# A change to a kernel

A Trainium2 kernel in raw Bass. Each change is traced through the code before it is run; then its result is given, and at the end why.

## The inputs

From the reference program:

~~~python
kernel_name = 'mk_cond_seq_d2_seqx_r4_4bc551'
~~~

The reference program's inputs, by name, type and shape:

~~~text
x: float32 [2, 1024, 288]
cond_1152: float32 [2, 288]
L0_cond_W_qkv: float32 [288, 864]
L0_cond_b_qkv: float32 [864]
L0_cond_W_proj: float32 [288, 288]
L0_cond_b_proj: float32 [288]
L0_cond_W_fc1: float32 [288, 1152]
L0_cond_b_fc1: float32 [1152]
L0_cond_W_fc2: float32 [1152, 288]
L0_cond_b_fc2: float32 [288]
L0_cond_W_ada: float32 [288, 1728]
L0_cond_b_ada: float32 [1728]
L1_cond_qkv_w: float32 [288, 864]
L1_cond_qkv_b: float32 [864]
L1_cond_proj_w: float32 [288, 288]
L1_cond_proj_b: float32 [288]
L1_cond_fc1_w: float32 [288, 1152]
L1_cond_fc1_b: float32 [1152]
L1_cond_fc2_w: float32 [1152, 288]
L1_cond_fc2_b: float32 [288]
L1_cond_ada_w: float32 [288, 1728]
L1_cond_ada_b: float32 [1728]
~~~

## The kernel

This version passes the check below. Parts that the changes do not touch are left out, as marked.

~~~python
from contextlib import ExitStack
import concourse.bass as bass
from concourse import mybir
F32 = mybir.dt.float32
F16 = mybir.dt.float16
BF16 = mybir.dt.bfloat16
ALU = mybir.AluOpType
ACT = mybir.ActivationFunctionType
AX = mybir.AxisListType
P = 128
B, L, C = 2, 1024, 288
H, D = 16, 18
FF = 4 * C
NT = B * L // P
TB = L // P
KB = 2
R = C - KB * P
EPS = 1e-6
HS, WS = 16.0, 64.0
UN = 1.0 / (HS * WS)
HG = 4
NG = B * H // HG
PARTS = 6
MR = 96
MROWS = 3 * HG
SK = PARTS * D + MROWS
# ... lines 27 to 29 left out
VW = 32
NW_QKV, NW_FC1, NW_FC2 = 3 * C, FF, C
def hidden_blocks_kernel(nc, x, cond, qkv_w, qkv_b, proj_w, proj_b, fc1_w, fc1_b, fc2_w, fc2_b,
                         ada_w, ada_b, identity, ones_rows, lo_rows, max_rows, zeros, out):
    gelus = [ACT.Gelu_apprx_tanh, ACT.Gelu]
    with ExitStack() as ctx:
        def sb(name, shape, dt=F32):
            return ctx.enter_context(nc.sbuf_tensor(name, shape, dt))
        def sem(name):
            return ctx.enter_context(nc.semaphore(name))
# ... lines 40 to 42 left out
        stacks = sb("stacks", [P, 2, 2, HG, L], BF16)
        stage = sb("stage", [P, 2, TB, HG, SK], BF16)
# ... lines 45 to 47 left out
        w_qkv = sb("w_qkv", [P, 5, NW_QKV], F16)
# ... lines 49 to 51 left out
        w_raw = sb("w_raw", [P, FF])
        w_mask = sb("w_mask", [P, FF], F16)
        ada = sb("ada", [P, B, 6, C])
# ... lines 55 to 76 left out
        cond_t = sb("cond_t", [96, 3 * B])
        silu_t = sb("silu_t", [96, 3 * B])
# ... lines 79 to 88 left out
        free2 = stacks[:].rearrange("p a m h n -> p (a m h n)")
# ... lines 90 to 92 left out
        ada_next = v_sb[:].rearrange("p t h d -> p (t h d)")[:, 0:B * 6 * C].rearrange(
            "p (b s n) -> p b s n", b=B, s=6)
        free3 = qk_sb[:].rearrange("p t n -> p (t n)")
        ada_w_sb = free3[0:96, 0:3 * 6 * C].rearrange("p (k n) -> p k n", k=3)
        ada_b_sb = free3[:, 3 * 6 * C:4 * 6 * C]
        cond_bc = free3[0:96, 4 * 6 * C:4 * 6 * C + 6 * P].rearrange("p (k n) -> p k n", n=P)
        bn_first = free3[:, 4 * 6 * C + 6 * P:4 * 6 * C + 6 * P + 6 * NT].rearrange("p (t n) -> p t n", n=6)
        ps = ctx.enter_context(nc.psum_tensor("ps", [P, 8, 512], F32))
        def bank(i):
            return ps[:, i, :]
# ... lines 103 to 108 stand in the diff
        free4 = stage[:].rearrange("p m t h s -> p (m t h s)").bitcast(F32)
        free5 = v_group[:].rearrange("p u k h d -> p (u k h d)")
        qk_prod = free2[:, 0:2 * D * H * H].bitcast(F32)
        qk_pair = free2[:, 2 * D * H * H:3 * D * H * H].bitcast(F32)
        ev_low = free4[:, 0:H // 2 * C]
        ev_high = [free4[:, H // 2 * C:H // 2 * C + H // 4 * C],
                   free5[:, 0:H // 4 * C]]
        head_s = free5[:, H // 4 * C:H // 4 * C + H * H].rearrange("p (h k) -> p h k", h=H)
        head_e = [o_cols[:, i, 0:H * H].rearrange("p (h k) -> p h k", h=H) for i in range(2)]
        head_max = o_cols[:, 0, H * H:H * H + H]
        head_sum = [o_cols[:, 0, H * H + H * (i + 1):H * H + H * (i + 2)] for i in range(2)]
        head_rec = [o_cols[:, 1, H * H + H * i:H * H + H * (i + 1)] for i in range(2)]
        turned_out = nc.dram_tensor("turned_out", (B, H, L, D), F32, kind="Internal").ap()
        qk_mult, qk_paired, qk_summed = sem("qk_mult"), sem("qk_paired"), sem("qk_summed")
        head_top, head_sub, head_exp = sem("head_top"), sem("head_sub"), sem("head_exp")
        head_total, head_inv = sem("head_total"), sem("head_inv")
# ... lines 125 to 132 stand in the diff
                                                      sem("rstd_ready"))
        xn_done = [sem(f"xn_done{i}") for i in range(3)]
        h_ready = [sem(f"h_ready{i}") for i in range(3)]
        hi_ready = [sem(f"hi_ready{i}") for i in range(3)]
        lo_ready = [sem(f"lo_ready{i}") for i in range(3)]
        turned = [sem(f"turned{i}") for i in range(3)]
# ... lines 139 to 145 stand in the diff
        scores_ready, probs_ready, pv_done = sem("scores_ready"), sem("probs_ready"), sem("pv_done")
        o_copied, o_turned, recip_done, o_ready = (sem("o_copied"), sem("o_turned"), sem("recip_done"),
                                                   sem("o_ready"))
        proj_mm, proj_y, x_mid = sem("proj_mm"), sem("proj_y"), sem("x_mid")
        fc1_mm, g_ready, g_hi, g_split = sem("fc1_mm"), sem("g_ready"), sem("g_hi"), sem("g_split")
        fc2_mm, fc2_y, fc2_g, x_new = sem("fc2_mm"), sem("fc2_y"), sem("fc2_g"), sem("x_new")
        out_done = sem("out_done")
        N_CONST = 8
        CONSTS = 16 * 4
        FULL, MIXED = 1, 6
        def weight_jobs(l):
            jobs = []
            for w, b, dst, n, done in ((qkv_w[l], qkv_b[l], w_qkv, NW_QKV, (qkv_mm, NT * l)),
                                       (proj_w[l], proj_b[l], w_proj, C, (proj_mm, NT * l)),
                                       (fc1_w[l], fc1_b[l], w_fc1, NW_FC1, (fc1_mm, 4 * FT * l))):
                for k in range(KB):
                    jobs.append(([(slice(0, P), w[k * P:(k + 1) * P, :])], n, dst[:, k, :], dst[:, KB + k, :], done))
                src = [(slice(R * i, R * i + R), w[KB * P:C, :]) for i in range(3)]
                src += [(slice(3 * R + i, 3 * R + i + 1), b.rearrange("(a n) -> a n", a=1)) for i in range(2)]
                src += [(slice(3 * R + 2, P), zeros[0:R - 2, 0:n])]
                jobs.append((src, n, dst[:, 4, :], None, done))
            fc2_v = fc2_w[l].rearrange("(f p) n -> p f n", p=P)
            for f0, f1 in ((0, 4), (4, 8), (8, 9)):
                n = (f1 - f0) * C
                jobs.append(([(slice(0, P), fc2_v[:, f0:f1, :])], n,
                             w_fc2[:, 0, f0:f1, :].rearrange("p f n -> p (f n)"),
                             w_fc2[:, 1, f0:f1, :].rearrange("p f n -> p (f n)"), (fc2_mm, NT * l)))
            return jobs
        JOBS = [weight_jobs(l) for l in range(2)]
        NJ = len(JOBS[0])
        QKV_JOBS, PROJ_JOBS, FC1_JOBS = 3, 6, 9
        ACT_JOBS = [(0, i) for i in range(QKV_JOBS)] + [(1, i) for i in range(QKV_JOBS, NJ)]
        LAG = 6
        FIRST, LAST = 8, NT
        PEELED = [n for n in range(NT + LAG + 1) if n < FIRST or n >= LAST]
        JOB_AT = {PEELED[i + 1]: QKV_JOBS + i for i in range(NJ - QKV_JOBS)}
# ... lines 182 to 190 stand in the diff
        FIRST_SIDE, END_SIDE, M_SLOT = 1, SLOTS - 2, SLOTS - 2
        side = []
        for j in range(HG):
            for i in range(2 * TB):
                if i in (4, 8) and j + 1 < HG:
                    side.append(("T", i // 4 - 1, j + 1))
                side.append(("S", j, i // 2, i % 2))
        cut = [len(side) * n // (END_SIDE - FIRST_SIDE) for n in range(END_SIDE - FIRST_SIDE + 1)]
        def slot_side(n):
            if n == 0:
                return [("T", 0, 0), ("T", 1, 0)], [], []
            if n == M_SLOT:
                return [], [], [("M",)]
            if n > M_SLOT:
                return [], [], []
            steps = side[cut[n - FIRST_SIDE]:cut[n - FIRST_SIDE + 1]]
# ... lines 207 to 212 stand in the diff
        NT_STEPS = 2 * HG
        NS_STEPS = 2 * TB * HG
        O_SLOTS = (SLOTS // QC + 1, 1)
        block = ctx.enter_context(nc.Block())
        @block.sync
        def _(sp):
            def load_ada(l):
                if l:
                    sp.wait_ge(part_step, 2 * PSTEPS * NG * l)
# ... lines 222 to 249 stand in the diff
            load_weights(0, 1, NJ)
            load_ada(1)
            load_weights(1, 0, QKV_JOBS)
            load_weights(1, QKV_JOBS, QKV_JOBS + 1)
            sp.wait_ge(fc2_y, NT)
            sp.dma_start(fc2_bias[:], fc2_b[1].rearrange("(a n) -> a n", a=1).to_broadcast([P, C])
                         ).then_inc(fc2_bias_in, 16)
            load_weights(1, QKV_JOBS + 1, NJ)
            for b in range(B):
                for t in range(TB):
                    sp.wait_ge(head_o, TB * b + t + 1)
                    sp.dma_start(turned_out[b, :, t * P:(t + 1) * P, :].rearrange("h p d -> p h d"),
                                 v_sb[:, TB * b + t, :, 0:D]).then_inc(o_stored, 16)
                sp.wait_ge(o_stored, 16 * TB * (b + 1))
                rows = turned_out[b].rearrange("h (a r) d -> (h a) (r d)", r=H).rearrange(
                    "(t p) (h d) -> p t h d", p=P, h=H)
                for t in range(TB):
                    sp.dma_start(v_sb[:, TB * b + t, :, 0:D], rows[:, t]).then_inc(o_loaded, 16)
            o_v = out.rearrange("b (t p) n -> p (b t) n", p=P)
            for c in range(4):
                sp.wait_ge(x_new, NT + 4 * c + 4)
                sp.dma_start(o_v[:, 4 * c:4 * c + 4, :], x_sb[:, 4 * c:4 * c + 4, :]).then_inc(out_done, 16)
            sp.wait_ge(out_done, 64)
        @block.gpsimd
        def _(pool):
            steps = [0]
            def chain(ins):
                steps[0] += 1
                ins.then_inc(w_step, 1)
                pool.wait_ge(w_step, steps[0])
# ... lines 280 to 286 stand in the diff
                    chain(nc.gpsimd.tensor_copy(dst_hi, w_raw[:, 0:n]))
                    if dst_lo is None:
                        chain(nc.gpsimd.tensor_scalar(w_mask[:, 0:n], dst_hi, lo_row[:, 0:1], None, ALU.mult))
                        last = nc.gpsimd.tensor_tensor(dst_hi, w_raw[:, 0:n], w_mask[:, 0:n], ALU.subtract)
                    else:
                        last = nc.gpsimd.tensor_tensor(dst_lo, w_raw[:, 0:n], dst_hi, ALU.subtract)
                    last.then_inc(w_ready, 1)
            def finish_weights(l, i):
# ... lines 295 to 303 stand in the diff
                    t = s - 6
                    pool.wait_ge(ev_mult, t + 1)
                    for i in range(2):
                        low = ev_low[:, H // 4 * C * i:H // 4 * C * (i + 1)]
                        nc.gpsimd.tensor_tensor(low, low, ev_high[i], ALU.add).then_inc(ev_paired, 1)
                if not isinstance(s, int) or s < NT:
                    pool.wait_ge(hi_ready[0], NT + s + 1)
                    nc.gpsimd.tensor_tensor(hs[u][:, 1, :], hn[u], hs[u][:, 0, :], ALU.subtract
                                            ).then_inc(lo_ready[0], 1)
                if not isinstance(s, int) or 0 <= s - 3 < NT:
# ... lines 314 to 318 left out
                    nc.gpsimd.tensor_tensor(qk_pair, qk_prod[:, 0:half], qk_prod[:, half:2 * half], ALU.add
# ... lines 320 to 324 left out
            def cut_parts(src, m, order, n):
                st = stage[:, m].rearrange("p t h s -> p (t h) s")
                src4 = src.rearrange("p t (h d) -> p t h d", d=D)
# ... lines 328 to 331 left out
                first = [order.index(i) for i in (1, 2, 3)]
# ... lines 333 to 336 left out
                nc.gpsimd.tensor_tensor(rs4, src4, z4, ALU.add).then_inc(part_step, 1)
                pool.wait_ge(part_step, PSTEPS * n + 1)
                nc.gpsimd.tensor_tensor(at(first[0]), rs, z3, ALU.add).then_inc(part_step, 1)
                pool.wait_ge(part_step, PSTEPS * n + 2)
                nc.gpsimd.tensor_tensor(rs, rs, at(first[0]), ALU.subtract).then_inc(part_step, 1)
                pool.wait_ge(part_step, PSTEPS * n + 3)
                nc.gpsimd.tensor_tensor(at(first[1]), rs, z3, ALU.add).then_inc(part_step, 1)
                pool.wait_ge(part_step, PSTEPS * n + 4)
                last = nc.gpsimd.tensor_tensor(at(first[2]), rs, at(first[1]), ALU.subtract)
                for part in range(PARTS):
# ... lines 347 to 350 left out
                    for lo, hi in pieces:
                        zeros_in = zero_col[:].unsqueeze(1).to_broadcast([P, TB * HG, hi - lo])
                        last = nc.gpsimd.tensor_tensor(at(part, lo, hi), at(f, lo, hi), zeros_in, ALU.add)
                last.then_inc(part_step, 1)
            def add_projection(l, t):
                pool.wait_ge(proj_y, NT * l + t + 1)
                nc.gpsimd.tensor_tensor(x_sb[:, t, :], x_sb[:, t, :], y_sb[:, t % 2, :], ALU.add
# ... lines 358 to 360 left out
            def group_parts(l, p, u, first_round):
# ... lines 362 to 366 left out
                else:
                    pool.wait_ge(stack_turned, NT_STEPS * n)
                for m, order in ((0, (1, 1, 2, 1, 3, 2)), (1, (1, 2, 1, 3, 1, 2))):
                    cols = bass.ds(p * (HG * D) + (1 - m) * C, HG * D)
                    cut_parts(qk_sb[:, TB * u:TB * (u + 1), cols], m, order, 2 * n + m)
                if first_round:
                    pool.wait_ge(v_ready, NT * l + TB * (u + 1))
                else:
                    pool.wait_ge(pv_done, SLOTS * (n - 1))
                nc.gpsimd.tensor_tensor(v_group[:, u, :, :, 0:D + 1],
                                        v_sb[:, TB * u:TB * (u + 1), bass.ds(p * HG, HG), :],
                                        zero_col[:].unsqueeze(1).unsqueeze(1).to_broadcast([P, TB, HG, D + 1]),
                                        ALU.add).then_inc(vg_ready, 1)
            chain(nc.gpsimd.memset(power[:], -0.5))
            chain(nc.gpsimd.memset(zero_col[:], 0.0))
# ... lines 382 to 385 left out
            for i in range(QKV_JOBS):
                finish_weights(0, i)
            for l in range(2):
                if l == 0:
# ... lines 390 to 394 left out
                    split_weights(0, QKV_JOBS, NJ)
# ... lines 396 to 421 left out
                if l == 0:
                    split_weights(1, 0, QKV_JOBS)
                def add_mlp(t):
# ... lines 425 to 429 left out
                    nc.gpsimd.tensor_tensor(x_sb[:, t, :], x_sb[:, t, :], y_sb[:, t % 2, :],
                                            ALU.add).then_inc(x_new, 1)
# ... lines 432 to 439 left out
        def _(dve):
# ... lines 441 to 453 left out
            def statistics(t, n):
# ... lines 455 to 459 left out
                nc.vector.tensor_tensor(mean_var[:, t, :], mv[:, 0, :], eps_pair[:], ALU.add
                                        ).then_inc(stat_ready, 1)
            def normalise(ph, t, u, n, k, b, s):
                nc.vector.scalar_tensor_tensor(xn[u], x_sb[:, t, :], mean_var[:, t, 0:1], ada[:, b, s + 1, :],
                                               ALU.subtract, ALU.mult).then_inc(xn_done[ph], 1)
                dve.wait_ge(rstd_ready, k + 1)
                dve.wait_ge(xn_done[ph], n + 1)
                nc.vector.scalar_tensor_tensor(hn[u], xn[u], rstd[:, bass.ds(t, 1)], ada[:, b, s, :],
                                               ALU.mult, ALU.add).then_inc(h_ready[ph], 1)
            def low_part(ph, i, n):
                dve.wait_ge(hi_ready[ph], n + 1)
                nc.vector.tensor_tensor(hs4[i][:, 1, :], hn[i % 2], hs4[i][:, 0, :], ALU.subtract
                                        ).then_inc(lo_ready[ph], 1)
            def add_ada_bias(l):
                dst = ada_next if l else ada
                dve.wait_ge(ada_in, 32 * (l + 1))
                for i in range(4 * B):
                    b, q = divmod(i, 4)
# ... lines 478 to 484 stand in the diff
                if l:
                    dve.wait_ge(x_new, NT)
                dve.wait_ge(ada_sum, 4 * B * (l + 1))
                nc.vector.tensor_scalar(ada[:, :, 0:4:3, :], src[:, :, 0:4:3, :], HS, None, ALU.mult)
                last = nc.vector.tensor_scalar(ada[:, :, 1:5:3, :], src[:, :, 1:5:3, :], 1.0, HS,
                                               ALU.add, ALU.mult)
                if l:
                    last = nc.vector.tensor_copy(ada[:, :, 2:6:3, :], src[:, :, 2:6:3, :])
                last.then_inc(ada_ready, 1)
# ... lines 494 to 497 left out
            def reduce_scores(g, k, bk):
                j, i = divmod(k, 2 * TB)
                dve.wait_ge(max_mm, NS_STEPS * g + k + 1)
                nc.vector.reduce_max(row_max[:, j, i // 2, i % 2:i % 2 + 1], bank(bk), AX.X
                                     ).then_inc(max_done, 1)
            def split_maxima(g):
# ... lines 504 to 512 left out
                nc.vector.tensor_tensor(rest, neg, at[:, :, :, 0], ALU.subtract).then_inc(split_done, 1)
# ... lines 514 to 516 left out
                nc.vector.tensor_tensor(at[:, :, :, 2], rest, at[:, :, :, 1], ALU.subtract
                                        ).then_inc(parts_ready, 1)
            def place_maxima(g, par, bk):
                dve.wait_ge(max_turned, g + 1)
                for j in range(HG):
                    nc.vector.tensor_copy(stacks[MR:MR + MROWS, par, 1, j, :],
                                          bank16(bk, BF16)[MR:MR + MROWS, :]).then_inc(max_row, 1)
            def normalise_o(g, p, u, c, bk):
                o = bank(bk).rearrange("p (k d) -> p k d", d=VW)
                dve.wait_ge(o_turned, QC * g + c + 1)
                nc.vector.reciprocal(o_recip[:, c].unsqueeze(2), o[:, :, D:D + 1]).then_inc(recip_done, 1)
                dve.wait_ge(recip_done, QC * g + c + 1)
                t0, n = TB * u + TB // QC * c, TB // QC
                nc.vector.tensor_tensor(
                    v_sb[:, t0:t0 + n, bass.ds(p * HG, HG), 0:D],
                    o[:, :, 0:D].rearrange("p (t h) d -> p t h d", h=HG),
                    o_recip[:, c].rearrange("p (t h) -> p t h", h=HG).unsqueeze(3).to_broadcast([P, n, HG, D]),
# ... lines 534 to 544 stand in the diff
                        if done == NS_STEPS:
                            split_maxima(g)
                    elif step[0] == "M":
                        place_maxima(g, par, side_bank(bk))
                    bk += 1
                return bk, done
            def attention_half(l, p, u, bk, with_side, first):
                g, done = NG * l + 2 * p + u, 0
                for n in range(SLOTS):
                    if n == O_SLOTS[0]:
                        normalise_o(g, p, u, 0, side_bank(bk))
                        bk += 1
                    if n == O_SLOTS[1] and not first:
                        normalise_o(g - 1, p if u else p - 1, 1 - u, 1, side_bank(bk))
# ... lines 559 to 562 left out
            def attention():
                bk, done = 0, 0
                for n in range(SLOTS):
# ... lines 566 to 573 left out
                normalise_o(NG - 1, HG - 1, 1, 1, side_bank(bk))
            def take_projection(l, t, u, peeled):
# ... lines 576 to 579 left out
                nc.vector.scalar_tensor_tensor(y_sb[:, u, :], bank(2 + u)[:, 0:C], UN, ada[:, t // TB, 2, :],
                                               ALU.mult, ALU.mult).then_inc(proj_y, 1)
            def proj_low(l, t, u):
                dve.wait_ge(hi_ready[1], NT * l + t + 1)
                nc.vector.scalar_tensor_tensor(hs[u][:, 1, :].rearrange("p (h d) -> p h d", d=D),
                                               v_sb[:, t, :, 0:D], HS,
                                               hs[u][:, 0, :].rearrange("p (h d) -> p h d", d=D),
                                               ALU.mult, ALU.subtract).then_inc(lo_ready[1], 1)
            def proj_step(l, s, u):
# ... lines 589 to 602 left out
                if inside(5):
                    nc.vector.bn_aggr(mv[:, 0, :], bn[:, 0, :]).then_inc(stat_agg, 1)
                    dve.wait_ge(stat_agg, n + 1)
                    nc.vector.tensor_tensor(mean_var[:, s - 5, :], mv[:, 0, :], eps_pair[:], ALU.add
# ... lines 607 to 609 left out
            def mlp_chunk(l, c, last):
                for f in range(FT):
                    n = FT * (4 * l + c) + f
                    if not last and f % 2 == 0:
# ... lines 614 to 619 left out
                    nc.vector.scalar_tensor_tensor(gs[:, f, 1, :], g_sb[f % 2], HS, gs[:, f, 0, :],
                                                   ALU.mult, ALU.subtract).then_inc(g_split, 1)
                for i in range(4 + 2):
                    if i < 4:
# ... lines 624 to 627 left out
                        nc.vector.scalar_tensor_tensor(y_sb[:, i % 2, :], bank(4 + i % 2)[:, 0:C], UN,
                                                       fc2_bias[:], ALU.mult, ALU.add).then_inc(fc2_y, 1)
# ... lines 630 to 642 left out
            def subtract_maxima(t):
                sums = bank(6)[:, 0:H * H].rearrange("p (h k) -> p h k", h=H)
# ... lines 645 to 649 left out
                nc.vector.tensor_tensor(head_s, sums, head_max.unsqueeze(2).to_broadcast([P, H, H]),
                                        ALU.subtract).then_inc(head_sub, 1)
            def weigh_v(t, u):
# ... lines 653 to 655 left out
                nc.vector.tensor_reduce(head_sum[u], head_e[u], AX.X, ALU.add).then_inc(head_total, 1)
                def part(dst, k0, k1):
                    n = k1 - k0
                    return nc.vector.tensor_tensor(
                        dst.rearrange("p (k h d) -> p k h d", k=n, h=H),
# ... lines 661 to 671 left out
            def normalise_heads(t, u):
                dve.wait_ge(head_inv, t + 1)
                dve.wait_ge(ev_summed, t + 1)
                nc.vector.tensor_tensor(v_sb[:, t, :, 0:D], bank(7)[:, 0:C].rearrange("p (h d) -> p h d", d=D),
# ... lines 676 to 684 left out
                    multiply_qk(s - 3)
                if inside(4):
                    subtract_maxima(s - 4)
                if inside(5):
                    weigh_v(s - 5, 1 - u)
                if inside(6):
                    normalise_heads(s - 6, u)
            def spread_cond():
                nc.vector.tensor_copy(cond_bc, silu_t[:].unsqueeze(2).to_broadcast([96, 3 * B, P])
# ... lines 694 to 700 stand in the diff
            for t in range(NT):
                nc.vector.bn_aggr(mean_var[:, t, :], bn_first[:, t, :]).then_inc(stat_agg, 1)
            dve.wait_ge(stat_agg, NT)
            nc.vector.tensor_scalar(mean_var[:, :, 1:2], mean_var[:, :, 1:2], EPS, None, ALU.add
                                    ).then_inc(stat_ready, NT)
            add_ada_bias(0)
            for l in range(2):
                scale_ada(l)
                if l == 0:
# ... lines 710 to 741 left out
                        i = (0, 1, None, 2, 3)[t - NT]
                        mlp_normalise(l, i, i)
                dve.wait_ge(fc2_bias_in, 16 * (l + 1))
                low_part(2, 3, NT * l + 3)
                mlp_chunk(l, 0, False)
                if l == 0:
                    add_ada_bias(1)
                with dve.Fori(1, 3) as c:
                    mlp_chunk(l, c, False)
# ... lines 751 to 757 stand in the diff
                src, n, dst_hi, dst_lo, (done, count) = JOBS[l][i]
                def chain(ins):
# ... lines 760 to 770 stand in the diff
                def inside(lag):
                    return not isinstance(s, int) or 0 <= s - lag < NT
                if inside(0):
                    high_part(0, u, NT + s, 2)
                if inside(2):
                    take_qkv(1, s - 2, u)
                if inside(0):
                    take_hT(0, u, NT + s, hT[u])
                if inside(4):
# ... lines 780 to 786 left out
            for i in range(QKV_JOBS):
                scale_weights(0, i)
            def high_part(ph, i, n, gap):
# ... lines 790 to 792 left out
                nc.scalar.activation(hs4[i][:, 0, :], hn[i % 2], ACT.Copy).then_inc(hi_ready[ph], 1)
            def take_hT(ph, u, n, dst):
                act.wait_ge(turned[ph], n + 1)
                nc.scalar.activation(dst, bank16(u, F16)[:, 0:5 * P].rearrange("p (k n) -> p k n", k=5),
                                     ACT.Copy).then_inc(hT_ready[ph], 1)
            def take_qkv(l, t, u):
                act.wait_ge(qkv_mm, NT * l + t + 1)
                nc.scalar.activation(qk_sb[:, t, 0:C], bank(2 + 2 * u)[:, 0:C], ACT.Copy, scale=UN * D ** -0.5)
                k = ps[:, 2 + 2 * u:4 + 2 * u, :].rearrange("p b n -> p (b n)")[:, C:C + 2 * (512 - C)]
                nc.scalar.activation(qk_sb[:, t, C:2 * C].rearrange("p (x n) -> p x n", x=2),
                                     k.rearrange("p (x n) -> p x n", x=2)[:, :, 0:C // 2], ACT.Copy, scale=UN
                                     ).then_inc(qk_ready, 1)
                nc.scalar.activation(v_sb[:, t, :, 0:D], bank(3 + 2 * u)[:, C // 2:HALF].rearrange(
                    "p (h d) -> p h d", d=D), ACT.Copy, scale=UN).then_inc(v_ready, 1)
            def qkv_tile(l, t, u, peeled):
                high_part(0, u, NT * l + t, 0 if peeled and l == 0 else 2)
                if not peeled:
                    take_qkv(l, t - 2, u)
                take_hT(0, u, NT * l + t, hT[u])
# ... lines 812 to 822 stand in the diff
                return bk, k
            def exponents(g, n, first, u_first, after_first):
                s = SLOTS * g + n
                if not first:
                    act.wait_ge(pv_done, s - 1)
                for pair in range(2):
                    if pair and n == KT:
                        copy_o(g, 0, u_first)
                    if pair and n == 0 and not u_first:
# ... lines 832 to 837 left out
            def copy_o(g, c, first):
                act.wait_ge(pv_done, SLOTS * g + KT * (c + 1))
                if not first:
                    act.wait_ge(o_turned, QC * (g - 1) + c + 1)
                nc.scalar.activation(o_cols[:, c, :], bank(6), ACT.Copy).then_inc(o_copied, 1)
            def attention_half(l, p, u, bk, with_side, first):
                g, k = NG * l + 2 * p + u, 0
                for n in range(SLOTS):
# ... lines 846 to 851 left out
            def attention():
                bk, k = 0, 0
                for n in range(SLOTS):
# ... lines 855 to 863 left out
            def proj_step(l, s, u):
                if not isinstance(s, int) or s < NT:
                    if not isinstance(s, int) or l or s > 1:
                        act.wait_ge(turned[1], NT * l + s - 1)
                    nc.scalar.activation(hs[u][:, 0, :].rearrange("p (h d) -> p h d", d=D), v_sb[:, s, :, 0:D],
                                         ACT.Copy, scale=HS).then_inc(hi_ready[1], 1)
                if not isinstance(s, int) or s:
                    take_hT(1, 1 - u, NT * l + s - 1, hT[1 - u])
            def mlp_chunk(l, c, last):
                t1 = 4 * (c + 1)
                for f in range(FT):
# ... lines 875 to 878 left out
                    nc.scalar.activation(g_sb[f % 2], bank(2 + f % 2), gelus[l], scale=UN).then_inc(g_ready, 1)
# ... lines 880 to 882 left out
                    nc.scalar.activation(gs[:, f, 0, :], g_sb[f % 2], ACT.Copy, scale=HS).then_inc(g_hi, 1)
                    if not last and f % 2 == 1:
                        high_part(2, f // 2, NT * l + t1 + f // 2, 4)
                if not last:
# ... lines 887 to 932 left out
        def _(pe):
            def turn(ph, u, n, first, parts=None, banks=2):
# ... lines 935 to 937 left out
                at = bank16(u, F16)
# ... lines 939 to 943 left out
                for i, part in enumerate((both[:, 0, KB * P:C], both[:, 1, KB * P:C], both[:, 0, KB * P:C],
                                          ones_blk[:])):
                    mm = nc.tensor.transpose(at[R * i:R * (i + 1), 4 * P:5 * P], part, ident16[:])
                mm.then_inc(turned[ph], 1)
            PRODUCTS = [(0, 0), (2, 0), (0, 2), (1, 1), (3, 1), (1, 3), (4, 4)]
            def qkv_mms(l, t, u, first):
# ... lines 950 to 953 left out
                for i, (a, w) in enumerate(PRODUCTS):
                    for o in range(2):
                        mm = nc.tensor.matmul(bank(2 + 2 * u + o)[:, 0:HALF], hT[u][:, a, :],
                                              w_qkv[:, w, o * HALF:(o + 1) * HALF],
                                              start=(i == 0), stop=(i == len(PRODUCTS) - 1))
                mm.then_inc(qkv_mm, 1)
            def head_step(s, u):
# ... lines 961 to 964 left out
                if inside(6):
# ... lines 966 to 968 left out
                    for k in range(H // 2):
                        if k % (H // 4) == 0:
                            pe.wait_ge(ev_paired, 2 * t + 1 + k // (H // 4))
                        mm = nc.tensor.matmul(bank(7)[:, 0:C], ident[:], ev_low[:, k * C:(k + 1) * C],
                                              start=(k == 0), stop=(k == H // 2 - 1))
                    mm.then_inc(ev_summed, 1)
                if inside(0):
                    turn(0, u, NT + s, isinstance(s, int) and s < 2)
                if inside(3):
                    t = s - 3
                    if not isinstance(s, int) or t:
                        pe.wait_ge(head_sub, t)
                    pe.wait_ge(qk_paired, t + 1)
                    for d in range(D // 2):
# ... lines 983 to 988 stand in the diff
                if step[0] == "T":
                    _, m, j = step
                    k = count["T"]
                    if k == 0:
                        pe.wait_ge(part_step, 2 * PSTEPS * (g + 1))
                    for t in range(TB):
                        mm = nc.tensor.transpose(bank16(bk, BF16)[0:SK, t * P:(t + 1) * P],
# ... lines 996 to 1012 stand in the diff
                    count["S"] += 1
                    return max_done, NS_STEPS * g + k + 1
                pe.wait_ge(parts_ready, g + 1)
                for t in range(TB):
                    mm = nc.tensor.transpose(bank16(bk, BF16)[MR:MR + MROWS, t * P:(t + 1) * P],
                                             max_parts[:, t, :], identb[:])
                mm.then_inc(max_turned, 1)
                return max_row, HG * (g + 1)
            def scores(g, u, n, pair, first):
                c, kt = divmod(n, KT)
                s = SLOTS * g + n
# ... lines 1024 to 1027 left out
                for j in (2 * pair, 2 * pair + 1):
                    mm = nc.tensor.matmul(bank(2 + j), stacks[0:SK, u, 0, j, kt * P:(kt + 1) * P],
                                          stacks[0:SK, u, 1, j, c * 512:(c + 1) * 512], start=True, stop=True)
                mm.then_inc(scores_ready, 1)
            def weigh(g, u, n, first):
                c, kt = divmod(n, KT)
                pe.wait_ge(probs_ready, 2 * (SLOTS * g + n) + 2)
# ... lines 1035 to 1038 left out
                for j in range(HG):
                    mm = nc.tensor.matmul(bank(6)[VW * j:VW * (j + 1), :], v_group[:, u, kt, j, :],
                                          probs[:, n % 2, j, :], start=(kt == 0), stop=(kt == KT - 1))
                mm.then_inc(pv_done, 1)
            def turn_o(g, c, bk, freed):
# ... lines 1044 to 1046 left out
                for q in range(TB // QC):
                    mm = nc.tensor.transpose(bank(bk)[:, q * P:(q + 1) * P], o_cols[:, c, q * P:(q + 1) * P],
                                             ident[:])
                mm.then_inc(o_turned, 1)
                return o_ready, QC * g + c + 1
            def attention_half(l, p, u, bk, recent, with_side, last, first):
                g, count = NG * l + 2 * p + u, {"T": 0, "S": 0}
                def side(steps, bk):
                    for step in steps:
                        freed = side_step(g + 1, 1 - u, step, count, side_bank(bk), recent.pop(0))
# ... lines 1057 to 1059 left out
                for n in range(SLOTS):
                    before, between, after = slot_side(n) if with_side else ([], [], [])
                    if n == O_SLOTS[0]:
                        recent.append(turn_o(g, 0, side_bank(bk), recent.pop(0)))
                        bk += 1
                    if n == O_SLOTS[1] and not first:
                        recent.append(turn_o(g - 1, 1, side_bank(bk), recent.pop(0)))
                        bk += 1
                    bk = side(before, bk)
                    if n < SLOTS - 1:
# ... lines 1070 to 1074 left out
                    else:
                        if not last:
                            scores(g + 1, 1 - u, 0, 0, False)
                        weigh(g, u, n, first)
                        if not last:
                            scores(g + 1, 1 - u, 0, 1, False)
                return bk
            def attention():
                bk, count = 0, {"T": 0, "S": 0}
                recent = [(hT_ready[0], NT - 1), (hT_ready[0], NT), (ada_sum, 4 * B)]
                for n in range(SLOTS):
                    for step in steps_of(n):
                        recent.append(side_step(0, 0, step, count, side_bank(bk), recent.pop(0)))
# ... lines 1088 to 1103 left out
                turn_o(NG - 1, 1, side_bank(bk), recent.pop(0))
            def proj_mms(l, t, u, first):
# ... lines 1106 to 1109 left out
                for i, (a, w) in enumerate(PRODUCTS):
                    mm = nc.tensor.matmul(bank(2 + u)[:, 0:C], hT[u][:, a, :], w_proj[:, w, :],
                                          start=(i == 0), stop=(i == len(PRODUCTS) - 1))
                mm.then_inc(proj_mm, 1)
            def proj_step(l, s, u):
                if not isinstance(s, int) or s > 1:
                    proj_mms(l, s - 2, u, isinstance(s, int) and s < 4)
                turn(1, u, NT * l + s, isinstance(s, int) and s < 2)
            def mlp_chunk(l, c, last):
                pe.wait_ge(hT_ready[2], NT * l + 4 * (c + 1))
                for f in range(FT):
# ... lines 1121 to 1123 left out
                    for i, (a, w) in enumerate(PRODUCTS):
                        mm = nc.tensor.matmul(bank(2 + f % 2), w_fc1[:, w, f * P:(f + 1) * P], h2T[:, a, :],
                                              start=(i == 0), stop=(i == len(PRODUCTS) - 1))
                    mm.then_inc(fc1_mm, 1)
                if not last:
                    for i in range(4):
                        turn(2, MLP_BANKS[i], NT * l + 4 * (c + 1) + i, False, hs4[i], 4)
                pe.wait_ge(g_split, FT * (4 * l + c + 1))
                for i in range(4):
# ... lines 1133 to 1135 left out
                    for f in range(FT):
                        for a, w in ((0, 0), (1, 0), (0, 1)):
                            mm = nc.tensor.matmul(bank(4 + i % 2)[:, 0:C], gs[:, f, a, i * P:(i + 1) * P],
                                                  w_fc2[:, w, f, :], start=(f == 0 and (a, w) == (0, 0)),
                                                  stop=(f == FT - 1 and (a, w) == (0, 1)))
                    mm.then_inc(fc2_mm, 1)
            def conditioning(l):
                pe.wait_ge(cond_ready, l + 1)
                pe.wait_ge(ada_in, 32 * (l + 1))
                if l:
# ... lines 1146 to 1155 stand in the diff
            pe.wait_ge(const_ready, 1)
            conditioning(0)
            for l in range(2):
# ... lines 1159 to 1164 stand in the diff
                    qkv_mms(l, 0, 0, True)
                    turn(0, 0, 2, False)
                    qkv_mms(l, 1, 1, True)
                    turn(0, 1, 3, False)
                    with pe.Fori(2, TB) as i:
                        for u in range(2):
                            qkv_mms(l, 2 * i + u - 2, u, False)
                            turn(0, u, 2 * i + u, False)
                    for u in range(2):
                        qkv_mms(l, NT - 2 + u, u, False)
                    attention()
                else:
                    pe.wait_ge(w_ready, NJ + QKV_JOBS)
# ... lines 1178 to 1182 left out
                    for s in range(LAST, NT + LAG + 1):
                        head_step(s, s % 2)
                        for n in early_proj(s):
                            if n == 0:
                                pe.wait_ge(w_ready, NJ + PROJ_JOBS)
# ... lines 1188 to 1198 left out
                for i in range(4):
                    turn(2, MLP_BANKS[i], NT * l + i, l == 0, hs4[i], 4)
                pe.wait_ge(w_ready, NJ * (l + 1))
                mlp_chunk(l, 0, False)
                if l == 0:
                    conditioning(1)
                    pe.wait_ge(ada_sum, 4 * B * 2)
# ... lines 1206 to 1213 left out
def kernel(**inputs):
# ... lines 1215 to 1238 left out
    out = nc.dram_tensor("out_0", (B, L, C), F32, kind="ExternalOutput").ap()
# ... lines 1240 to 1242 left out
~~~

## The check

Each version is built for the chip and then run in the instruction-level simulator with its race detector on. The run must end, and the outputs must be finite and agree with the reference within bounds. A version can fail by a data race, a semaphore race, a deadlock, NaN or inf, wrong values, a read of memory that it has not written, or a refusal by the build. The simulator fills memory that was never written with NaN and refuses most reads of bytes that still belong to an earlier tile.

## Change 1, to the kernel above

~~~diff
--- before.py
+++ after.py
@@ -103,6 +103,8 @@
         HALF = 3 * C // 2
         def bank16(i, dt):
             return ps[:, i, :].bitcast(dt)
+        def ada_bank(l, i):
+            return 6 + i % 2 if l else i
         MLP_BANKS = (0, 1, 6, 7)
         def side_bank(i):
             return (0, 1, 7)[i % 3]
@@ -125,8 +127,9 @@
         ev_mult, ev_paired, ev_summed, head_o = sem("ev_mult"), sem("ev_paired"), sem("ev_summed"), sem("head_o")
         o_stored, o_loaded = sem("o_stored"), sem("o_loaded")
         const_in, const_ready = sem("const_in"), sem("const_ready")
-        x_in, ada_in, fc2_bias_in = sem("x_in"), sem("ada_in"), sem("fc2_bias_in")
+        x_in, cond_in, ada_in, fc2_bias_in = sem("x_in"), sem("cond_in"), sem("ada_in"), sem("fc2_bias_in")
         w_in, w_ready, w_step, w_scaled = sem("w_in"), sem("w_ready"), sem("w_step"), sem("w_scaled")
+        w_first = [sem(f"w_first{i}") for i in range(3)]
         silu_ready, cond_ready = sem("silu_ready"), sem("cond_ready")
         ada_mm, ada_sum, ada_ready = sem("ada_mm"), sem("ada_sum"), sem("ada_ready")
         stat_raw, stat_agg, stat_ready, rstd_ready = (sem("stat_raw"), sem("stat_agg"), sem("stat_ready"),
@@ -139,7 +142,7 @@
         hT_ready = [sem(f"hT_ready{i}") for i in range(3)]
         qkv_mm, qk_ready, v_ready = sem("qkv_mm"), sem("qk_ready"), sem("v_ready")
         part_step, vg_ready = sem("part_step"), sem("vg_ready")
-        stack_turned, stack_ready, stack_first = sem("stack_turned"), sem("stack_ready"), sem("stack_first")
+        stack_turned, stack_by_act, stack_by_dve = sem("stack_turned"), sem("stack_by_act"), sem("stack_by_dve")
         max_mm, max_done, neg_done, split_done = (sem("max_mm"), sem("max_done"), sem("neg_done"),
                                                   sem("split_done"))
         parts_ready, max_turned, max_row = sem("parts_ready"), sem("max_turned"), sem("max_row")
@@ -182,9 +185,15 @@
         def early_proj(s):
             first = NT + 2
             return (2 * (s - first), 2 * (s - first) + 1) if first <= s < first + TB // 2 else ()
+        def raw(l, i):
+            if (l, i) in ACT_JOBS[1:QKV_JOBS]:
+                return stacks[:].rearrange("p a m h n -> p (a m h n)").bitcast(F32)[:, NW_QKV * (i - 1):NW_QKV * i]
+            return w_raw[:, 0:JOBS[l][i][1]]
         def loaded(l, i):
-            jobs = (JOBS[0] + JOBS[1])[0:NJ * l + i + 1]
-            return 16 * sum(len(job[0]) for job in jobs)
+            if (l, i) in ACT_JOBS[0:QKV_JOBS]:
+                return w_first[i], 16 * len(JOBS[l][i][0])
+            jobs = (JOBS[0] + JOBS[1])[QKV_JOBS:NJ * l + i + 1]
+            return w_in, 16 * sum(len(job[0]) for job in jobs)
         def scaled(l, i):
             return sum(2 + (JOBS[a][b][3] is None) for a, b in ACT_JOBS[0:ACT_JOBS.index((l, i)) + 1])
         SLOTS = 2 * KT
@@ -207,6 +216,8 @@
             between, after = (len(steps) + 1) // 4, len(steps) // 2
             before = len(steps) - between - after
             return steps[:before], steps[before:before + between], steps[before + between:]
+        BY_DVE = [(0, 0), (1, 0), (0, 1), (1, 1)]
+        TURNS = [step[1:] for n in range(SLOTS) for step in sum(slot_side(n), []) if step[0] == "T"]
         def steps_of(n):
             return sum(slot_side(n), [])
         PSTEPS = 5
@@ -222,28 +233,27 @@
                 sp.dma_start(ada_w_sb, ada_w[l].rearrange("(k p) n -> p k n", p=96)).then_inc(ada_in, 16)
                 sp.dma_start(ada_b_sb, ada_b[l].rearrange("(a n) -> a n", a=1).to_broadcast([P, 6 * C])
                              ).then_inc(ada_in, 16)
+            with nc.allow_non_contiguous_dma(reason="576 numbers"):
+                for b in range(B):
+                    sp.dma_start(cond_t[:].rearrange("p (k b) -> p k b", b=B)[:, :, b],
+                                 cond[b].rearrange("(k p) -> p k", p=96)).then_inc(cond_in, 16)
             sp.dma_start(ident[:], identity).then_inc(const_in, 16)
             sp.dma_start(ones_raw[:], ones_rows).then_inc(const_in, 16)
             sp.dma_start(max_raw[:], max_rows).then_inc(const_in, 16)
             sp.dma_start(lo_row[:], lo_rows).then_inc(const_in, 16)
-            with nc.allow_non_contiguous_dma(reason="576 numbers"):
-                for b in range(B):
-                    sp.dma_start(cond_t[:].rearrange("p (k b) -> p k b", b=B)[:, :, b],
-                                 cond[b].rearrange("(k p) -> p k", p=96)).then_inc(x_in, 16)
             load_ada(0)
             x_v = x.rearrange("b (t p) n -> p (b t) n", p=P)
             for q in range(4):
                 sp.dma_start(x_sb[:, 4 * q:4 * q + 4, :], x_v[:, 4 * q:4 * q + 4, :]).then_inc(x_in, 16)
             def load_weights(l, lo, hi):
                 for i in range(lo, hi):
-                    if NJ * l + i:
+                    if NJ * l + i >= QKV_JOBS:
                         sp.wait_ge(w_ready, NJ * l + i)
                     for rows, src in JOBS[l][i][0]:
-                        n = JOBS[l][i][1]
-                        dst = w_raw[rows, 0:n]
+                        dst = raw(l, i)[rows, :]
                         if len(src.shape) == 3:
                             dst = dst.rearrange("p (f n) -> p f n", n=C)
-                        sp.dma_start(dst, src).then_inc(w_in, 16)
+                        sp.dma_start(dst, src).then_inc(loaded(l, i)[0], 16)
             load_weights(0, 0, 1)
             sp.dma_start(fc2_bias[:], fc2_b[0].rearrange("(a n) -> a n", a=1).to_broadcast([P, C])
                          ).then_inc(fc2_bias_in, 16)
@@ -280,7 +290,7 @@
             def split_weights(l, first, end):
                 for i in range(first, end):
                     src, n, dst_hi, dst_lo, (done, count) = JOBS[l][i]
-                    pool.wait_ge(w_in, loaded(l, i))
+                    pool.wait_ge(*loaded(l, i))
                     if l:
                         pool.wait_ge(done, count)
                     chain(nc.gpsimd.tensor_scalar(w_raw[:, 0:n], w_raw[:, 0:n], WS, None, ALU.mult))
@@ -295,9 +305,9 @@
                 _, n, dst_hi, dst_lo, _ = JOBS[l][i]
                 pool.wait_ge(w_scaled, scaled(l, i))
                 if dst_lo is None:
-                    last = nc.gpsimd.tensor_tensor(dst_hi, w_raw[:, 0:n], w_mask[:, 0:n], ALU.subtract)
+                    last = nc.gpsimd.tensor_tensor(dst_hi, raw(l, i), w_mask[:, 0:n], ALU.subtract)
                 else:
-                    last = nc.gpsimd.tensor_tensor(dst_lo, w_raw[:, 0:n], dst_hi, ALU.subtract)
+                    last = nc.gpsimd.tensor_tensor(dst_lo, raw(l, i), dst_hi, ALU.subtract)
                 last.then_inc(w_ready, 1)
             def head_step(s, u):
                 if not isinstance(s, int) or 0 <= s - 6 < NT:
@@ -478,7 +488,7 @@
                     cols = slice(q * 6 * C // 4, (q + 1) * 6 * C // 4)
                     dve.wait_ge(ada_mm, 4 * B * l + i + 1)
                     nc.vector.tensor_tensor(dst[:, b].rearrange("p s n -> p (s n)")[:, cols],
-                                            bank(6 + i % 2)[:, 0:6 * C // 4], ada_b_sb[:, cols], ALU.add
+                                            bank(ada_bank(l, i))[:, 0:6 * C // 4], ada_b_sb[:, cols], ALU.add
                                             ).then_inc(ada_sum, 1)
             def scale_ada(l):
                 src = ada_next if l else ada
@@ -534,11 +544,11 @@
                     ALU.mult).then_inc(o_ready, 1)
             def side_slot(g, par, n, bk, done):
                 for step in steps_of(n):
-                    if step[0] == "T" and step[2] == 0:
-                        k = NT_STEPS * g + step[1] + 1
-                        dve.wait_ge(stack_turned, k)
-                        nc.vector.tensor_copy(stacks[0:SK, par, step[1], 0, :], bank16(side_bank(bk), BF16)[0:SK, :]
-                                              ).then_inc(stack_first, 1)
+                    if step[0] == "T" and step[1:] in BY_DVE:
+                        _, m, j = step
+                        dve.wait_ge(stack_turned, NT_STEPS * g + TURNS.index((m, j)) + 1)
+                        nc.vector.tensor_copy(stacks[0:SK, par, m, j, :], bank16(side_bank(bk), BF16)[0:SK, :]
+                                              ).then_inc(stack_by_dve, 1)
                     elif step[0] == "S":
                         reduce_scores(g, done, side_bank(bk))
                         done += 1
@@ -694,7 +704,7 @@
                                       ).then_inc(cond_ready, 1)
             dve.wait_ge(silu_ready, 1)
             spread_cond()
-            dve.wait_ge(x_in, 16 * 6)
+            dve.wait_ge(x_in, 16 * 4)
             for t in range(NT):
                 nc.vector.bn_stats(bn_first[:, t, :], x_sb[:, t, :]).then_inc(stat_raw, 1)
             dve.wait_ge(stat_raw, NT)
@@ -751,7 +761,7 @@
                 mlp_chunk(l, 3, True)
         @block.scalar
         def _(act):
-            act.wait_ge(x_in, 16 * 6)
+            act.wait_ge(cond_in, 16 * B)
             nc.scalar.activation(silu_t[:], cond_t[:], ACT.Silu).then_inc(silu_ready, 1)
             steps = [0]
             def scale_weights(l, i):
@@ -760,11 +770,11 @@
                     steps[0] += 1
                     ins.then_inc(w_scaled, 1)
                     act.wait_ge(w_scaled, steps[0])
-                act.wait_ge(w_in, loaded(l, i))
+                act.wait_ge(*loaded(l, i))
                 if l:
                     act.wait_ge(done, count)
-                chain(nc.scalar.activation(w_raw[:, 0:n], w_raw[:, 0:n], ACT.Copy, scale=WS))
-                chain(nc.scalar.activation(dst_hi, w_raw[:, 0:n], ACT.Copy))
+                chain(nc.scalar.activation(raw(l, i), raw(l, i), ACT.Copy, scale=WS))
+                chain(nc.scalar.activation(dst_hi, raw(l, i), ACT.Copy))
                 if dst_lo is None:
                     chain(nc.scalar.activation(w_mask[:, 0:n], dst_hi, ACT.Copy, scale=lo_row[:, 0:1]))
             def head_step(s, u):
@@ -812,11 +822,11 @@
             def take_stack(g, par, step, k, bk):
                 act.wait_ge(stack_turned, NT_STEPS * g + k + 1)
                 nc.scalar.activation(stacks[0:SK, par, step[1], step[2], :], bank16(bk, BF16)[0:SK, :],
-                                     ACT.Copy).then_inc(stack_ready, 1)
+                                     ACT.Copy).then_inc(stack_by_act, 1)
             def side_slot(g, par, n, bk, k):
                 for step in steps_of(n):
                     if step[0] == "T":
-                        if step[2]:
+                        if step[1:] not in BY_DVE:
                             take_stack(g, par, step, k, side_bank(bk))
                         k += 1
                     bk += 1
@@ -983,6 +993,9 @@
                         mm = nc.tensor.matmul(bank(6)[:, 0:H * H], ident[:], qk_pair[:, d * H * H:(d + 1) * H * H],
                                               start=(d == 0), stop=(d == D // 2 - 1))
                     mm.then_inc(qk_summed, 1)
+            def stack_taken(g, m, j):
+                mine = [turn for turn in TURNS if (turn in BY_DVE) == ((m, j) in BY_DVE)]
+                return (stack_by_dve if (m, j) in BY_DVE else stack_by_act), len(mine) * g + mine.index((m, j)) + 1
             def side_step(g, par, step, count, bk, freed):
                 sem_freed, value = freed
                 pe.wait_ge(sem_freed, value)
@@ -996,17 +1009,13 @@
                                                  stage[:, m, t, j, :], identb[:])
                     mm.then_inc(stack_turned, 1)
                     count["T"] += 1
-                    if j == 0:
-                        return stack_first, 2 * g + m + 1
-                    return stack_ready, (NT_STEPS - 2) * g + k - 1
+                    return stack_taken(g, m, j)
                 if step[0] == "S":
                     _, j, t, half = step
                     k = count["S"]
                     if k % (2 * TB) == 0:
-                        if j == 0:
-                            pe.wait_ge(stack_first, 2 * (g + 1))
-                        else:
-                            pe.wait_ge(stack_ready, (NT_STEPS - 2) * g + 2 * j)
+                        for m in range(2):
+                            pe.wait_ge(*stack_taken(g, m, j))
                     nc.tensor.matmul(bank(bk), stacks[0:SK, par, 1, j, t * P:(t + 1) * P],
                                      stacks[0:SK, par, 0, j, half * 512:(half + 1) * 512],
                                      start=True, stop=True).then_inc(max_mm, 1)
@@ -1146,10 +1155,10 @@
                     pe.wait_ge(hT_ready[2], 8)
                 for i in range(4 * B):
                     b, q = divmod(i, 4)
-                    if i > 1:
+                    if l and i > 1:
                         pe.wait_ge(ada_sum, 4 * B * l + i - 1)
                     for k in range(3):
-                        mm = nc.tensor.matmul(bank(6 + i % 2)[:, 0:6 * C // 4], cond_bc[:, k * B + b, :],
+                        mm = nc.tensor.matmul(bank(ada_bank(l, i))[:, 0:6 * C // 4], cond_bc[:, k * B + b, :],
                                               ada_w_sb[:, k, q * 6 * C // 4:(q + 1) * 6 * C // 4],
                                               start=(k == 0), stop=(k == 2))
                     mm.then_inc(ada_mm, 1)
@@ -1159,6 +1168,7 @@
                 if l:
                     pe.wait_ge(fc2_y, NT * l)
                 if l == 0:
+                    pe.wait_ge(ada_sum, 4 * B)
                     turn(0, 0, 0, True)
                     turn(0, 1, 1, True)
                     pe.wait_ge(w_ready, QKV_JOBS)
~~~

### Trace

1. The hunks, in order.
- `ada_bank(l, i)`: PSUM bank `i` in layer 0, `6 + i % 2` in layer 1.
- New semaphores `cond_in` and `w_first[0..2]`; `stack_ready`/`stack_first` become `stack_by_act`/`stack_by_dve`.
- `raw(l, i)`: raw buffer of a weight job; jobs (0,1) and (0,2) move into `stacks`. `loaded` now returns a pair.
- `BY_DVE`, `TURNS`: who copies which transposed stack.
- SP: the cond DMAs move first, onto `cond_in`; weight loads wait on `w_ready` only from job 3.
- Pool: `split_weights` unpacks the pair, `finish_weights` reads `raw`.
- DVE: bias add reads `ada_bank`; `side_slot` copies four stacks; `x_in` wait is 64.
- ACT: waits `cond_in`, scales `raw`, skips the stacks of `BY_DVE`.
- PE: `stack_taken`, new waits in `side_step`, `conditioning` banks, a new `ada_sum` wait.

2. Size and shape of `raw`. `stacks` holds 2*2*4*1024 = 16384 BF16 per partition, so 8192 fp32. Job 1 takes [0:864], job 2 [864:1728]. Both jobs have n = `NW_QKV` = 864, so the shapes match `dst_hi`, `w_mask[:, 0:n]` and the sources. Job 2 has rows 0:32, 32:64, 64:96, 96, 97 and 98:128, which is all 128 partitions. The fp32 views start at multiples of 4 bytes. Every byte is written before ACT reads it.

3. Load counts. `ACT_JOBS[0:3]` is (0,0), (0,1), (0,2). `w_first` targets are 16, 16 and 96, each the whole sum on its own semaphore. The Trainium skill's DMA page says only the full 16 per DMA means landed, and advises one semaphore per in-flight slot; the three concurrent jobs do not share one. For job (0,3) the list is `[3:4]`; for (1,0) it is `[3:NJ+1]`. These match the DMAs posted on `w_in`. Could a later job fill an earlier count? Job 4's load waits `w_ready` 4, hence after job 3 was consumed. Closed.

4. Buffer reuse of `w_raw`. Job 3's load waits `w_ready` >= 3. Pool increments it once per finished job 0, 1, 2, and job 0's pool read of `w_raw` comes after ACT's scaling through `w_scaled`. Thus no DMA overwrites a raw weight in use. ACT may now run ahead of Pool: totals 2, 4, 7 from `scaled`. Pool waits 2, 4, 7 in turn, and running ahead touches only other raw regions, distinct `dst_hi` slices and `w_mask` once. Each ACT step waits on its predecessor by `chain`.

5. Does something else use the start of `stacks` in early layer 0? The users of `free2` at lines 90 to 92 are left out. In the layer-1 head phase `qk_prod` and `qk_pair` cover BF16 elements 0 to 13824 of it, while the same `head_step` uses `hn`, `hs` and `hT`. The new raw data covers BF16 elements 0 to 3456. So these phase-0 buffers cannot live there without breaking that phase. Aliases for the MLP come after attention. Nothing printed conflicts.

6. Raw data against attention's first stack writes. Before `qkv_mms`, PE executes `pe.wait_ge(w_ready, QKV_JOBS)`, so Pool has finished reading both regions. The first transposes that raise `stack_turned` come after that on PE, and ACT and DVE write `stacks` only after `stack_turned`. The overwrite is ordered after the last read.

7. Moved cond. Two DMAs fill all columns of `cond_t` ("(k b)", b = 0 and 1) and raise `cond_in` to 32 = 16*B, the ACT wait. `x_in` now gets exactly four DMAs, 64, which is the DVE wait before `bn_stats`. A left-out wait for 96 would hang, but none is printed. Does ACT lose an order it needed for `lo_row`? The old wait was on `x_in`, never on `const_in`. Whether lines 780 to 786 wait on `const_in` is not shown; the later weight loads are still issued after `lo_row`, so the change does not alter that.

8. Conditioning, layer 0. i = 0: bank 0; i = 3: bank 3; i = 7: bank 7. Each gets 432 fp32, within 512. DVE waits `ada_mm` i+1 and reads bank i while PE writes a later bank, so no bank is shared and the removed wait is not needed. Afterwards PE waits `ada_sum` 8 before `turn(0, 0, 0, True)` writes bank 0. DVE reaches `add_ada_bias(0)` after x statistics, which need only loads and `silu_ready`; there is no cycle. In attention, side bank 7 is covered by `(ada_sum, 4 * B)`, and bank 6 comes after the same wait. In layer 1, i = 2 waits 8+1 = 9 for bank 6, unchanged.

9. Turn order. `side` places T at i = 4 and 8 with m = 0 and 1, so `TURNS` is (0,0),(1,0),(0,1),(1,1),(0,2),(1,2),(0,3),(1,3). `sum(slot_side(n), [])` joins lists and includes slot 0. DVE waits 8g+1, 8g+2, 8g+3, 8g+4. ACT still increments `k` for every T, so it takes k = 4..7 and waits 8g+5..8g+8. Together they copy each stack once.

10. `stack_taken`. Each `mine` has four entries. (0,1) gives `stack_by_dve` 4g+3, (1,1) gives 4g+4, (0,2) gives `stack_by_act` 4g+1, (1,3) gives 4g+4. In group 0, the S step for j = 1 waits 3 and 4; group 7, j = 3 waits ACT's 31 and 32. Each semaphore has one incrementing engine whose queue is strict FIFO, so values are met by the intended copies. The returned pair also frees the side bank: the next PE write to that bank waits for exactly the reader of it.

11. Deadlock by giving j = 1 to DVE? PE issues T(0,1) in the same sequence DVE walks. DVE's preceding `reduce_scores` need `max_mm` of earlier PE steps; PE's recycled banks need earlier DVE steps. No wait looks ahead of the common order.

12. Overwrites inside `stacks`. `scores` of group g-1 read parity `par`; the transposes for g+1 come later on PE. The skill says matmuls complete in program order, so `stack_turned` implies those reads ended. `place_maxima` writes rows 96:108 of all four j after `max_turned`. PE has by then waited on both copies of j = 1 by DVE and j = 3 by ACT, and the earlier ones by count. The double write is ordered across both engines.

13. Other checks. Four semaphores are added, against the 256 on the core, of which some are reserved. The comprehension variable `turn` does not rebind the function `turn`. Operands stay legal: DVE copies BF16 from PSUM to SBUF, and Pool reads only SBUF.

14. No fault is found. The riskiest new access is the early DMA into `stacks`; it closes at `pe.wait_ge(w_ready, QKV_JOBS)` against later writers, with the left-out aliases the remaining uncertainty. The eight-bank conditioning closes at `pe.wait_ge(ada_sum, 4 * B)`. The forecast is a pass.

Verdict before the run: it passes the check (chance of passing: 88 in 100).

### Result

The version passed the check.

## Why change 1 passed

A near version failed with a semaphore race:

~~~text
SemaphoreRace: Activation (I-3883) waits for semaphore $120 w_in >= 16, which can be met by SP (I-64) (incremented it to 16) and also by SP (I-72) (incremented it to 128): on hardware the wait may pass after either.
~~~

From that version to this one:

~~~diff
--- before.py
+++ after.py
@@ -130,4 +130,5 @@
         x_in, cond_in, ada_in, fc2_bias_in = sem("x_in"), sem("cond_in"), sem("ada_in"), sem("fc2_bias_in")
         w_in, w_ready, w_step, w_scaled = sem("w_in"), sem("w_ready"), sem("w_step"), sem("w_scaled")
+        w_first = [sem(f"w_first{i}") for i in range(3)]
         silu_ready, cond_ready = sem("silu_ready"), sem("cond_ready")
         ada_mm, ada_sum, ada_ready = sem("ada_mm"), sem("ada_sum"), sem("ada_ready")
@@ -190,6 +191,8 @@
             return w_raw[:, 0:JOBS[l][i][1]]
         def loaded(l, i):
-            jobs = (JOBS[0] + JOBS[1])[0:NJ * l + i + 1]
-            return 16 * sum(len(job[0]) for job in jobs)
+            if (l, i) in ACT_JOBS[0:QKV_JOBS]:
+                return w_first[i], 16 * len(JOBS[l][i][0])
+            jobs = (JOBS[0] + JOBS[1])[QKV_JOBS:NJ * l + i + 1]
+            return w_in, 16 * sum(len(job[0]) for job in jobs)
         def scaled(l, i):
             return sum(2 + (JOBS[a][b][3] is None) for a, b in ACT_JOBS[0:ACT_JOBS.index((l, i)) + 1])
@@ -251,5 +254,5 @@
                         if len(src.shape) == 3:
                             dst = dst.rearrange("p (f n) -> p f n", n=C)
-                        sp.dma_start(dst, src).then_inc(w_in, 16)
+                        sp.dma_start(dst, src).then_inc(loaded(l, i)[0], 16)
             load_weights(0, 0, 1)
             sp.dma_start(fc2_bias[:], fc2_b[0].rearrange("(a n) -> a n", a=1).to_broadcast([P, C])
@@ -288,5 +291,5 @@
                 for i in range(first, end):
                     src, n, dst_hi, dst_lo, (done, count) = JOBS[l][i]
-                    pool.wait_ge(w_in, loaded(l, i))
+                    pool.wait_ge(*loaded(l, i))
                     if l:
                         pool.wait_ge(done, count)
@@ -768,5 +771,5 @@
                     ins.then_inc(w_scaled, 1)
                     act.wait_ge(w_scaled, steps[0])
-                act.wait_ge(w_in, loaded(l, i))
+                act.wait_ge(*loaded(l, i))
                 if l:
                     act.wait_ge(done, count)
~~~

The change removes the `w_ready` wait before the loads of jobs (0,1) and (0,2): `if NJ * l + i >= QKV_JOBS:`. Their DMAs can therefore be in flight together with the DMA of job (0,0).

In the near version all three jobs still incremented `w_in`. They have 1, 1 and 6 DMAs, so the total is 8 * 16 = 128. ACT's wait for 16 could then be met by SP (I-64), likely the load of job (0,0), or by SP (I-72), which brings the count to 128 and is likely the last DMA of job (0,2). Before the change, `sp.wait_ge(w_ready, NJ * l + i)` kept each job's DMAs behind the previous job's use.

This version sends each early job to its own semaphore through `return w_first[i], 16 * len(JOBS[l][i][0])`. The targets are 16, 16 and 96, each the full sum on that semaphore. Later jobs count on `w_in` from `QKV_JOBS` and still wait on `w_ready`.

The rule comes from the message, and the Trainium skill's page "DMA: Bandwidth & Descriptors" supports it: DMAs in flight that share a semaphore can meet a count before the awaited data has landed. How the near version behaves on a chip was not run.

The trace in hindsight. The forecast was right. Step 3 decided it: it gives targets 16, 16 and 96, notes that the three concurrent jobs share no semaphore, and asks whether a later job could fill an earlier count. Recounted, the figures hold, as do the 3456 BF16 elements of step 2's regions, the `scaled` totals 2, 4, 7 in step 4 and the stack counts up to 31 and 32 in step 10. Step 5 rested on left-out aliases of `free2` and an inference from the layer-1 phase; step 7 rested on left-out lines for waits on `x_in` and `const_in`. The pass settles both doubts for the simulator only. Step 14 ranked the `stacks` reuse as riskiest; the near version broke at the shared load semaphore instead.

To carry over. When a wait between DMA loads is removed so that several are in flight, list every DMA that increments the semaphore a consumer waits on, and check that every increment a wait does not count is ordered after that wait or after the increments it counts.
